# A change to a kernel

A Trainium2 kernel in raw Bass. Each change is traced through the code before it is run; then its result is given, and at the end why.

## The inputs

From the reference program:

~~~python
kernel_name = 'mk_macaron_d1_jaxref_r4_af1aa5'
~~~

The reference program's inputs, by name, type and shape:

~~~text
L0_attn_x: float32 [16, 1024, 256]
L0_attn_norm_w: float32 [256]
L0_attn_w_in: float32 [256, 1024]
L0_attn_conv_w: float32 [512, 1, 4]
L0_attn_conv_b: float32 [512]
L0_attn_w_x: float32 [512, 48]
L0_attn_w_dt: float32 [16, 512]
L0_attn_b_dt: float32 [512]
L0_attn_A_log: float32 [512, 16]
L0_attn_D: float32 [512]
L0_attn_w_out: float32 [512, 256]
L0_ffn_w_gate: float32 [704, 256]
L0_ffn_w_up: float32 [704, 256]
L0_ffn_w_down: float32 [256, 704]
~~~

## The kernel

This version passes the check below. Parts that the changes do not touch are left out, as marked.

~~~python
import concourse.bass as bass
from concourse import mybir
from contextlib import ExitStack
F32 = mybir.dt.float32
I32 = mybir.dt.int32
ALU = mybir.AluOpType
ACT = mybir.ActivationFunctionType
AX = mybir.AxisListType
P = 128
SEQS, L, D = 16, 1024, 256
DI, NS, TAPS = 512, 16, 4
RANK = 16
FF = 704
BLK = 16
SHARE = 0.92
KEPT = (1, 5)
H_HAND = 11
LEAD = 12
SIDE = (3,)
NT = L // P
KD = D // P
ND = DI // P
FK = -(-FF // P)
HALF = 512
LN_EPS = 1e-5
RMS_EPS = 2.0 ** -23
TO_STEP = float(2 ** 22)
SIXTH = 1.0 / 6.0
SIXTH_UP = (1.0 / 6.0) * (1.0 + 2.0 ** -22)
TINY = 1e-12
ROW_B, ROW_C, ROW_DT = 0, NS, 2 * NS
ROWS = 3 * NS
def blocks(ap):
    return ap.rearrange("p (a b) -> p a b", b=BLK)
def spread(ap, rows, n):
    return ap.unsqueeze(2).to_broadcast([rows, n, BLK])
def macaron_kernel(nc, x, norm_w, w_in, conv_w, conv_b, w_x, w_dt, b_dt, a_log, d_skip, w_out,
                   w_gate, w_up, w_down, out):
    ctx = ExitStack()
    with ctx:
        sb = lambda name, shape, dt=F32: ctx.enter_context(nc.sbuf_tensor(name, shape, dt))
        sem = lambda name: ctx.enter_context(nc.semaphore(name))
# ... lines 43 to 45 left out
        x_late = sb("x_late", [P, NT, D])
        xnT = sb("xnT", [P, KD, L])
        y = sb("y", [P, NT, DI])
        delta = sb("delta", [P, ND, L])
        du = sb("du", [P, ND, L])
        decay = sb("decay", [P, ND, L])
        drive = sb("drive", [P, ND, L])
        h = sb("h", [P, ND, L])
        bsb = sb("bsb", [P, 2, L])
        b_rows = nc.dram_tensor("b_rows", (NS, L), F32, kind="Internal").ap()
        csb = sb("csb", [P, NT, 2 * NS])
        xq2 = sb("xq2", [P, 2, D])
        xm2 = sb("xm2", [P, 2, D])
        th = sb("th", [P, FF])
        hq2 = sb("hq2", [P, 2, FF])
        hm2 = sb("hm2", [P, 2, FF])
        side = sb("side", [P, DI])
        kept = sb("kept", [P, len(KEPT), DI])
        xqT = sb("xqT", [P, KD, P])
        hqT = sb("hqT", [P, FK, P])
        wgu = sb("wgu", [P, KD, 2 * FF])
        wd = sb("wd", [P, FK, D])
        win = sb("win", [P, KD, 2 * DI])
        wx = sb("wx", [P, ND, ROWS])
        wdt = sb("wdt", [P, DI])
        wout = sb("wout", [P, ND, D])
        ident = sb("ident", [P, P])
        a_neg = sb("a_neg", [P, ND, NS])
        cw = sb("cw", [P, ND, TAPS])
        cb = sb("cb", [P, ND])
        dsk = sb("dsk", [P, ND])
        bdt = sb("bdt", [P, ND])
        nw = sb("nw", [P, KD])
        GROUPS = 3
        st = sb("st", [P, NT, 6])
        mv = sb("mv", [P, GROUPS, NT, 2])
        var_eps = sb("var_eps", [P, GROUPS, NT])
        rstd = sb("rstd", [P, GROUPS, NT])
        ssq = sb("ssq", [P, NT])
        ms_eps = sb("ms_eps", [P, NT])
        rrms = sb("rrms", [P, NT])
        m_half = sb("m_half", [P, NT])
        XB, HB = D // BLK, FF // BLK
        x_scale, xr = sb("x_scale", [P, 2, XB]), sb("x_inv", [P, XB])
        xa = sb("x_absmax", [P, XB])
        h_scale, hr = sb("h_scale", [P, 2, HB]), sb("h_inv", [P, HB])
        ha = sb("h_absmax", [P, HB])
        ps = ctx.enter_context(nc.psum_tensor("ps", [P, 8 * HALF], F32))
        bank = lambda k, n=1: ps[:, k * HALF:(k + n) * HALF]
        gu_ps = ps[:, 0:2 * FF]
        b3 = bank(3)
        names = """loaded stored prep_v prep_p prep_a prep_t
            stats_done rstd_done xl_done sq_done rr_done xn_done resid_done xnT_ps xnT_sb xs_ps
            tap0_done conv_done tanh_u_done u_done xd_ps xd_sb b_out b_in_even b_in_odd kept_read kept_sum kept_out cT_ps c_sb dt_ps
            dt_done e_step e_done ln_done sp_step sp_rest delta_done du_done ud_done udT_ps y_init
            decay_done drive_done scan_done hT_ps y_acc side_read side_sum
            tap_step xq_step x_magic_done x_round xq_done xqT_ps xqT_sb gu_done tanh_g_done h_done h_step
            q_done h_round hq_done hqT_ps hqT_sb down_ps ffn_done
            z_ps yT_ps tanh_z_done z_done f_done o_ps late_done stat_step""".split()
        S = {n: sem(n) for n in names}
        def clear_semaphores():
            every = list(S.values())
            with nc.Block() as block:
                @block.sync
                def _(sp):
                    for s in every[0::5]:
                        sp.sem_clear(s)
                @block.gpsimd
                def _(g):
                    for s in every[1::5]:
                        g.sem_clear(s)
                @block.scalar
                def _(a):
                    for s in every[2::5]:
                        a.sem_clear(s)
                @block.vector
                def _(v):
                    for s in every[3::5]:
                        v.sem_clear(s)
                @block.tensor
                def _(t):
                    for s in every[4::5]:
                        t.sem_clear(s)
        V, A, G, T = nc.vector, nc.scalar, nc.gpsimd, nc.tensor
        def grid_ops(src, dst, mag, absmax, scale, inv, rows, n):
            r = slice(0, rows)
            return [
                lambda: V.tensor_reduce(absmax[r], blocks(src), AX.X, ALU.max, apply_absolute_value=True),
                lambda: V.tensor_scalar(inv[r], absmax[r], SIXTH_UP, TINY, ALU.mult, ALU.max),
                lambda: V.reciprocal(inv[r], inv[r]),
                lambda: V.tensor_scalar(scale[r], absmax[r], SIXTH, TINY, ALU.mult, ALU.max),
                lambda: V.tensor_tensor(blocks(dst), blocks(src), spread(inv[r], rows, n), ALU.mult),
                lambda: V.tensor_scalar(mag.bitcast(I32), dst.bitcast(I32), 0x7F800000, 0x00400000,
                                        ALU.bitwise_and, ALU.bitwise_or),
                lambda: V.tensor_scalar(mag, mag, 1.5, TO_STEP, ALU.max, ALU.mult),
                lambda: V.tensor_tensor(dst, dst, mag, ALU.add),
                lambda: V.tensor_tensor(dst, dst, mag, ALU.subtract),
                lambda: V.tensor_tensor(blocks(dst), blocks(dst), spread(scale[r], rows, n), ALU.mult),
            ]
        n_full = FF // P
        rest = FF - n_full * P
        raw_g, raw_u = delta[:, 0:2, :], du[:, 0:2, :]
        raw_g = raw_g.rearrange("p a (b d) -> p (a b) d", d=D)
        raw_u = raw_u.rearrange("p a (b d) -> p (a b) d", d=D)
        raw_d = decay[:, 0:2, :][:, :, 0:FF]
        mag_w = drive[:, 0, 0:FF]
        tiles_w = []
        for i in range(n_full + (rest > 0)):
            rows = P if i < n_full else rest
            tiles_w.append((raw_g[0:rows, i, :], rows, [wgu[:, c, i * P:i * P + rows] for c in range(KD)], 0.5))
            tiles_w.append((raw_u[0:rows, i, :], rows, [wgu[:, c, FF + i * P:FF + i * P + rows] for c in range(KD)], 1.0))
        for i in range(D // P):
            tiles_w.append((raw_d[:, i, :], P, [wd[0:min(P, FF - k * P), k, i * P:(i + 1) * P] for k in range(FK)], 1.0))
        n_loads = [0]
        with nc.Block() as block:
            @block.sync
            def _(sp):
                def load(dst, src, **kw):
                    sp.dma_start(dst, src, **kw).then_inc(S["loaded"], 16)
                    n_loads[0] += 1
                for raw, w in ((raw_g, w_gate), (raw_u, w_up)):
                    load(raw[:, 0:n_full, :], w[0:n_full * P, :].rearrange("(i p) k -> p i k", p=P))
                    load(raw[0:rest, n_full, :], w[n_full * P:FF, :])
                load(raw_d, w_down.rearrange("(i p) k -> p i k", p=P))
                load(win[:, :, :], w_in.rearrange("(c p) n -> p c n", p=P))
                load(wout[:, :, :], w_out.rearrange("(c p) n -> p c n", p=P))
                wxv = w_x.rearrange("(c p) n -> p c n", p=P)
                load(drive[:, 1, 0:ND * 3 * NS].rearrange("p (c n) -> p c n", c=ND), wxv)
                load(wdt[ROW_DT:ROW_DT + RANK, :], w_dt)
                load(a_neg[:, :, :], a_log.rearrange("(c p) n -> p c n", p=P))
                load(cw[:, :, :], conv_w.rearrange("(c p) o k -> p c (o k)", p=P))
                for dst, v in ((cb, conv_b), (dsk, d_skip), (bdt, b_dt)):
                    load(dst[:, :], v.rearrange("(c p) -> p c", p=P), allow_slow_non_contiguous=True)
                load(nw[:, :], norm_w.rearrange("(c p) -> p c", p=P), allow_slow_non_contiguous=True)
                load(x_in[:, :, :], x[0].rearrange("(t p) d -> p t d", p=P))
                sp.wait_ge(S["loaded"], 16 * n_loads[0])
            @block.gpsimd
            def _(g):
                G.memset(m_half[:, :], -0.5)
                G.memset(wd[:, :, :], 0.0)
                G.memset(hqT[:, :, :], 0.0)
                G.memset(ident[:, :], 0.0).then_inc(S["prep_p"], 1)
                g.wait_ge(S["prep_p"], 1)
                G.affine_select(out=ident[:, :], in_=ident[:, :], compare_op=ALU.not_equal, fill=1.0,
                                base=0, pattern=[[-1, P]], channel_multiplier=1).then_inc(S["prep_p"], 1)
            @block.scalar
            def _(a):
                a.wait_ge(S["loaded"], 16 * n_loads[0])
                A.activation(a_neg[:, :, :], a_neg[:, :, :], ACT.Exp).then_inc(S["prep_a"], 1)
            @block.vector
            def _(v):
                done = 0
                def link(ins):
                    nonlocal done
                    done += 1
                    ins.then_inc(S["prep_v"], 1)
                    v.wait_ge(S["prep_v"], done)
                v.wait_ge(S["loaded"], 16 * n_loads[0])
                v.wait_ge(S["prep_p"], 2)
                link(V.tensor_scalar(cw[:, :, :], cw[:, :, :], 0.5, None, ALU.mult))
                link(V.tensor_scalar(cb[:, :], cb[:, :], 0.5, None, ALU.mult))
                link(V.tensor_scalar(win[:, :, DI:2 * DI], win[:, :, DI:2 * DI], 0.5, None, ALU.mult))
                wxr = drive[:, 1, 0:ND * 3 * NS].rearrange("p (c n) -> p c n", c=ND)
                link(V.tensor_copy(wx[:, :, ROW_B:ROW_B + 2 * NS], wxr[:, :, RANK:RANK + 2 * NS]))
                link(V.tensor_copy(wx[:, :, ROW_DT:ROW_DT + RANK], wxr[:, :, 0:RANK]))
                v.wait_ge(S["prep_a"], 1)
                link(V.tensor_scalar(a_neg[:, :, :], a_neg[:, :, :], -1.0, None, ALU.mult))
                turns = 0
                for raw, rows, dsts, factor in tiles_w:
                    n = raw.shape[-1]
                    for op in grid_ops(raw, raw, mag_w[0:rows, 0:n], ha[:, 0:n // BLK], h_scale[:, 0, 0:n // BLK],
                                       hr[:, 0:n // BLK], rows, n // BLK):
                        link(op())
                    for k, dst in enumerate(dsts):
                        turns += 1
                        v.wait_ge(S["prep_t"], turns)
                        kk = dst.shape[0]
                        link(V.tensor_scalar(dst, bank(k % 8)[0:kk, 0:rows], factor, None, ALU.mult))
            @block.tensor
            def _(t):
                t.wait_ge(S["prep_p"], 2)
                t.wait_ge(S["loaded"], 16 * n_loads[0])
                at = 3 + 2 + 1
                for raw, rows, dsts, factor in tiles_w:
                    at += 10
                    t.wait_ge(S["prep_v"], at)
                    for k, dst in enumerate(dsts):
                        kk = dst.shape[0]
                        T.transpose(bank(k % 8)[0:kk, 0:rows], raw[:, k * P:k * P + kk],
                                    ident[0:rows, 0:rows]).then_inc(S["prep_t"], 1)
                    at += len(dsts)
        clear_semaphores()
        MIX, FFN1, FFN2 = range(3)
        FFN_SRC = {FFN1: x_in, FFN2: x_late}
        FFN_DST = {FFN1: x_mid, FFN2: x_late}
        PAIR = [bank(4, 2), bank(6, 2)]
        xl = h[:, 0:2, :].rearrange("p a (b d) -> p (a b) d", d=D)
        xn = drive[:, 0:2, :].rearrange("p a (b d) -> p (a b) d", d=D)
        junk = delta[:, 0:2, :].rearrange("p a (b d) -> p (a b) d", d=D)
        u = decay
        dt_pair = lambda d: PAIR[(d + 1) % 2]
        def half(buffer, e):
            return buffer[:, e % ND, (e // ND) * HALF:(e // ND + 1) * HALF]
        def state(n):
            return (drive, h)[n % 2]
        def b_of(n):
            return bsb[:, (n + 1) % 2, :]
        def b_in(n):
            return S["b_in_odd" if n % 2 else "b_in_even"], 16 * (n // 2 + 1)
        def wide(d):
            return y[:, 2 * d:2 * d + 2, :].rearrange("p a b -> p (a b)")
        def seq_rows(b):
            s = x[b] if isinstance(b, int) else x[bass.ds(b, 1)].rearrange("o l d -> (o l) d")
            return s.rearrange("(t p) d -> p t d", p=P)
        def out_rows(b, tt):
            s = out[b] if isinstance(b, int) else out[bass.ds(b, 1)].rearrange("o l d -> (o l) d")
            return s[tt * P:(tt + 1) * P, :]
        X_COST = [200, 335, 80, 170, 80, 335, 200, 200, 0, 0, 0]
        H_COST = [800, 800, 800, 90, 350, 90, 800, 430, 430, 800, 800, 0]
        ROOM = dict(gate_up=1200, down=430, stats=0, layer_norm=0, tap=0, act_u=0, shift_dt=0, gated=0, late=0, skip_start=0, scan_0=2000,
                    rms_norm=7000, turn_in=928, first_in=6000, project_in=5460, tanh_u=1110, project_x=12000,
                    project_dt=4200, log=1000, softplus=1819, sum_start=595, first_feed=3000, scan=2000, state=1388,
                    accumulate=420, gate_z=2000, project_out=1500)
        GU_EDGES = [0, HALF, FF, 2 * HALF, 2 * FF]
        def ffn_steps(tiles):
            n = len(tiles)
            steps = []
            of = lambda i, name, *args, cost=0: steps.append((cost, name, i, *args)) if 0 <= i < n else None
            def x_all(i):
                if i < n and (i == 0 or tiles[i][0] != tiles[i - 1][0]):
                    steps.append((3500, "stats", tiles[i][0]))
                for k, c in enumerate(X_COST):
                    of(i, "x_step", k, cost=c)
            x_all(0)
            of(0, "x_turn")
            x_all(1)
            for k in range(4):
                of(0, "gate_up", k, cost=ROOM["gate_up"])
            for i in range(n + 2):
# ... lines 285 to 297 left out
                for k in range(3):
                    of(i - 1, "down", k, cost=ROOM["down"])
                of(i, "h_step", 10, cost=H_COST[10])
                of(i, "h_step", 11, cost=H_COST[11])
                x_all(i + 2)
                for k in range(3, FK):
                    of(i - 1, "down", k, cost=ROOM["down"])
            return steps
        def mixer_steps():
            steps = []
            add = lambda name, *args, room=0: steps.append((room, name, *args))
            add("stats", MIX, room=ROOM["stats"])
            for k in range(NT):
                add("layer_norm", k, room=ROOM["layer_norm"])
            add("rms_norm", room=ROOM["rms_norm"])
            for c in range(KD):
                add("turn_in", c, room=ROOM["turn_in"])
            add("keep_resid")
# ... lines 316 to 345 left out
            for n in range(2):
                for d in range(ND):
                    if n == 0:
                        add("decay", 0, d)
                    add("feed", n, d, room=ROOM["first_feed"] if n == 0 else 0)
            for n in range(NS + 1):
                for d in range(ND):
                    if n < NS:
                        add("scan", n, d, room=ROOM["scan" if n else "scan_0"])
                    if n + 1 < NS:
                        add("decay", n + 1, d)
                    if n:
                        for k in (2 * d, 2 * d + 1):
# ... lines 359 to 394 left out
        def merged(long, short, share):
            whole = sum(c for c, *_ in long) * share
            part = sum(c for c, *_ in short) or 1
            order, at, done, gone = [step[1:] for step in short[:LEAD]], LEAD, 0, 0
            for step in long:
                order.append(step[1:])
                gone += step[0]
                while at < len(short) and done * whole <= gone * part:
                    order.append(short[at][1:])
                    done += short[at][0]
                    at += 1
            return order + [step[1:] for step in short[at:]]
        by_vector = [k for k in range(NT) if k not in SIDE + KEPT]
        def sums(n, k, before=False):
            if k in KEPT:
                return S["kept_read"], len(KEPT) * n + KEPT.index(k) + 1
            if k in SIDE:
                return S["side_read" if before else "side_sum"], len(SIDE) * n + SIDE.index(k) + 1
            return S["y_acc"], len(by_vector) * n + by_vector.index(k) + 1
        def all_sums(wait):
            wait(S["y_acc"], len(by_vector) * NS)
            if SIDE:
                wait(S["side_sum"], len(SIDE) * NS)
            wait(S["kept_out"], len(KEPT))
        def take(order, parts):
            for name, *args in order:
                if name in parts:
                    parts[name](*args)
        def turn(mix, tiles, load_next, store_of):
# ... lines 424 to 428 left out
            with nc.Block() as block:
                @block.sync
                def _(sp):
                    def ffn_out(i):
                        which, tt = tiles[i]
                        if which == FFN2:
                            sp.wait_ge(S["ffn_done"], i + 1)
                            sp.dma_start(out_rows(store_of, tt), x_late[:, tt, :]).then_inc(S["stored"], 16)
                    def b_fetch(n):
                        if n == 0:
                            sp.wait_ge(S["xd_sb"], 1)
                            sp.dma_start(b_rows, bsb[ROW_B:ROW_B + NS, 0, :]).then_inc(S["b_out"], 16)
                            sp.wait_ge(S["b_out"], 16)
                        elif n == 1:
                            sp.wait_ge(S["c_sb"], 1)
                            sp.wait_ge(S["dt_ps"], ND)
                        else:
                            sp.wait_ge(S["drive_done"], ND * (n - 1))
                        sp.dma_start(b_of(n), b_rows[n].partition_broadcast(P)).then_inc(b_in(n)[0], 16)
                    take(order, dict(ffn_out=ffn_out, b_fetch=b_fetch))
                    if load_next is not None:
                        sp.wait_ge(S["ffn_done"], n_tiles)
                        sp.dma_start(x_in[:, :, :], seq_rows(load_next)).then_inc(S["loaded"], 16)
                        sp.wait_ge(S["loaded"], 16)
                    if n_store:
                        sp.wait_ge(S["stored"], 16 * n_store)
                @block.gpsimd
                def _(g):
                    def stats(grp):
                        k = place[grp]
                        g.wait_ge(S["stats_done"], k + 1)
                        G.tensor_scalar(var_eps[:, grp, :], mv[:, grp, :, 1], LN_EPS, None, ALU.add)\
                            .then_inc(S["rstd_done"], 1)
                        g.wait_ge(S["rstd_done"], 2 * k + 1)
                        G.tensor_tensor(rstd[:, grp, :], var_eps[:, grp, :], m_half[:, :], ALU.pow)\
                            .then_inc(S["rstd_done"], 1)
                    def rms_norm():
                        g.wait_ge(S["sq_done"], NT)
                        G.tensor_scalar(ms_eps[:, :], ssq[:, :], 1.0 / D, RMS_EPS, ALU.mult, ALU.add)\
                            .then_inc(S["rr_done"], 1)
                        g.wait_ge(S["rr_done"], 1)
                        G.tensor_tensor(rrms[:, :], ms_eps[:, :], m_half[:, :], ALU.pow).then_inc(S["rr_done"], 1)
                    def keep_resid():
                        for k in range(2):
                            hv = slice(k * NT // 2, (k + 1) * NT // 2)
                            G.tensor_tensor(resid[:, hv, :], x_mid[:, hv, :], xl[:, hv, :], ALU.add)\
                                .then_inc(S["resid_done"], 1)
                    def delta_u(d):
                        g.wait_ge(S["delta_done"], d + 1)
                        G.tensor_tensor(du[:, d, :], delta[:, d, :], u[:, d, :], ALU.mult).then_inc(S["du_done"], 1)
                    def feed(n, d):
                        if n == 0:
                            g.wait_ge(S["du_done"], d + 1)
                        elif n == 1:
                            g.wait_ge(S["udT_ps"], NT)
                        else:
                            g.wait_ge(S["hT_ps"], NT * (n - 1))
                        g.wait_ge(*b_in(n))
                        G.tensor_tensor(state(n)[:, d, :], du[:, d, :], b_of(n), ALU.mult)\
                            .then_inc(S["drive_done"], 1)
                    def softplus(d, k):
                        if k == 2:
                            g.wait_ge(S["sp_step"], 2 * d + 1)
                            G.tensor_tensor(drive[:, d, :], du[:, d, :], drive[:, d, :], ALU.subtract)\
                                .then_inc(S["sp_rest"], 1)
                        elif k == 3:
                            g.wait_ge(S["sp_rest"], d + 1)
                            g.wait_ge(S["sp_step"], 2 * d + 2)
                            G.tensor_tensor(delta[:, d, :], delta[:, d, :], drive[:, d, :], ALU.add)\
                                .then_inc(S["delta_done"], 1)
                    def accumulate(n, k):
                        if k in SIDE:
                            at = len(SIDE) * n + SIDE.index(k)
                            g.wait_ge(S["side_read"], at + 1)
                            if n:
                                g.wait_ge(*sums(n - 1, k))
                            else:
                                g.wait_ge(S["y_init"], NT)
                            G.tensor_tensor(y[:, k, :], y[:, k, :], side[:, :], ALU.add).then_inc(S["side_sum"], 1)
                    def x_step(i, k):
                        xq, xm = xq2[:, i % 2, :], xm2[:, i % 2, :]
                        if k == 8:
                            g.wait_ge(S["x_magic_done"], i + 1)
                            G.tensor_tensor(xq, xq, xm, ALU.add).then_inc(S["x_round"], 1)
                        elif k == 9:
                            g.wait_ge(S["x_round"], 2 * i + 1)
                            G.tensor_tensor(xq, xq, xm, ALU.subtract).then_inc(S["x_round"], 1)
                        elif k == 10:
                            g.wait_ge(S["x_round"], 2 * i + 2)
                            G.tensor_tensor(blocks(xq), blocks(xq), spread(x_scale[:, i % 2, :], P, XB), ALU.mult)\
                                .then_inc(S["xq_done"], 1)
                    def h_step(i, k):
# ... lines 521 to 523 left out
                        if H_HAND <= k < 11:
                            if k > H_HAND:
                                g.wait_ge(S["h_round"], (11 - H_HAND) * i + k - H_HAND)
                            G.tensor_tensor(hq, hq, mag, ALU.add if k == 9 else ALU.subtract).then_inc(S["h_round"], 1)
                        elif k == 11:
                            if H_HAND < 11:
# ... lines 530 to 536 left out
                def _(a):
                    def layer_norm(k):
                        a.wait_ge(S["xl_done"], k + 1)
                        A.activation(junk[:, k, :], xl[:, k, :], ACT.Square, accum_out=ssq[:, k:k + 1])\
                            .then_inc(S["sq_done"], 1)
                    def rms_norm():
                        a.wait_ge(S["rr_done"], 2)
                        for k in range(NT):
                            A.activation(xn[:, k, :], xl[:, k, :], ACT.Copy, scale=rrms[:, k:k + 1])\
                                .then_inc(S["xn_done"], 1)
                    def turn_in(c):
                        a.wait_ge(S["xnT_ps"], c + 1)
                        A.activation(xnT[:, c, :], PAIR[c], ACT.Copy, scale=nw[:, c:c + 1]).then_inc(S["xnT_sb"], 1)
                    def tap0(d):
                        a.wait_ge(S["xs_ps"], d + 1)
                        A.activation(drive[:, d, :], PAIR[d % 2], ACT.Identity, bias=cb[:, d:d + 1],
                                     scale=cw[:, d, TAPS - 1:TAPS]).then_inc(S["tap0_done"], 1)
                    def tanh_u(d):
                        a.wait_ge(S["conv_done"], d + 1)
                        A.activation(wide(d), drive[:, d, :], ACT.Tanh).then_inc(S["tanh_u_done"], 1)
                    def project_x():
                        a.wait_ge(S["xd_ps"], 1)
                        A.activation(bsb[0:ROWS, 0, :], PAIR[0][0:ROWS, :], ACT.Copy).then_inc(S["xd_sb"], 1)
                    def turn_c():
                        a.wait_ge(S["cT_ps"], 1)
                        A.activation(csb[:, :, :].rearrange("p t n -> p (t n)"), PAIR[1][:, 0:NT * 2 * NS], ACT.Copy)\
                            .then_inc(S["c_sb"], 1)
                    def shift_dt(d):
                        a.wait_ge(S["dt_done"], d + 1)
                        A.activation(du[:, d, :], delta[:, d, :], ACT.Abs).then_inc(S["e_step"], 1)
                        a.wait_ge(S["e_step"], d + 1)
                        A.activation(du[:, d, :], du[:, d, :], ACT.Exp, scale=-1.0).then_inc(S["e_done"], 1)
                    def log(d):
                        a.wait_ge(S["e_done"], d + 1)
                        A.activation(wide(d), du[:, d, :], ACT.Ln, bias=1.0).then_inc(S["ln_done"], 1)
                    def skip_start(d):
                        a.wait_ge(S["resid_done"], 2)
                        A.activation(h[:, d, :], u[:, d, :], ACT.Copy, scale=dsk[:, d:d + 1]).then_inc(S["ud_done"], 1)
                    def sum_start(k):
                        a.wait_ge(S["delta_done"], ND)
                        a.wait_ge(S["udT_ps"], k + 1)
                        to = kept[:, KEPT.index(k), :] if k in KEPT else y[:, k, :]
                        A.activation(to, bank(6 + k % 2), ACT.Copy).then_inc(S["y_init"], 1)
                    def decay_of(n, d):
                        if n == 0:
                            a.wait_ge(S["du_done"], d + 1)
                        else:
                            a.wait_ge(S["scan_done"], ND * (n - 1) + d + 1)
                        A.activation(decay[:, d, :], delta[:, d, :], ACT.Exp, scale=a_neg[:, d, n:n + 1])\
                            .then_inc(S["decay_done"], 1)
                    def accumulate(n, k):
                        if k in KEPT:
                            j = KEPT.index(k)
                            a.wait_ge(S["hT_ps"], NT * n + k + 1)
                            a.wait_ge(S["kept_sum"], len(KEPT) * n + j + 1)
                            A.activation(kept[:, j, :], bank(6 + k % 2), ACT.Copy, scale=csb[:, k, NS + n:NS + n + 1])\
                                .then_inc(S["kept_read"], 1)
                        elif k in SIDE:
                            at = len(SIDE) * n + SIDE.index(k)
                            a.wait_ge(S["hT_ps"], NT * n + k + 1)
                            if at:
                                a.wait_ge(S["side_sum"], at)
                            A.activation(side[:, :], bank(6 + k % 2), ACT.Copy, scale=csb[:, k, NS + n:NS + n + 1])\
                                .then_inc(S["side_read"], 1)
                    def keep_out():
                        a.wait_ge(S["kept_sum"], len(KEPT) * (NS + 1))
                        for j, k in enumerate(KEPT):
                            A.activation(y[:, k, :], bank(4 + j), ACT.Copy).then_inc(S["kept_out"], 1)
                    def project_z(e):
                        a.wait_ge(S["z_ps"], e + 1)
                        A.activation(half(delta, e), bank(4 + e % 2), ACT.Tanh).then_inc(S["tanh_z_done"], 1)
                    def x_turn(i):
                        a.wait_ge(S["xqT_ps"], i + 1)
                        A.activation(xqT[:, :, :].rearrange("p c t -> p (c t)"), b3[:, 0:KD * P], ACT.Copy)\
                            .then_inc(S["xqT_sb"], 1)
                    def gate_up(i, k):
                        if k == 3:
                            a.wait_ge(S["gu_done"], i + 1)
                            if i:
                                a.wait_ge(S["h_done"], i)
                            A.activation(th[:, :], gu_ps[:, 0:FF], ACT.Tanh).then_inc(S["tanh_g_done"], 1)
                    def h_turn(i):
                        a.wait_ge(S["hqT_ps"], 2 * i + 1)
                        A.activation(hqT[:, 0:4, :].rearrange("p c t -> p (c t)"), b3, ACT.Copy)\
                            .then_inc(S["hqT_sb"], 1)
                    def h_turn_rest(i):
                        a.wait_ge(S["hqT_ps"], 2 * i + 2)
                        A.activation(hqT[:, 4, :], b3[:, 0:P], ACT.Copy)
                        A.activation(hqT[0:FF - 5 * P, 5, :], b3[0:FF - 5 * P, P:2 * P], ACT.Copy)\
                            .then_inc(S["hqT_sb"], 1)
# ... lines 627 to 633 left out
                def _(t):
                    def turn_in(c):
                        t.wait_ge(S["xn_done"], NT)
                        for k in range(NT):
                            last = T.transpose(PAIR[c][:, k * P:(k + 1) * P], xn[:, k, c * P:(c + 1) * P], ident[:, :])
                        last.then_inc(S["xnT_ps"], 1)
                    def project_in(d):
                        t.wait_ge(S["xnT_sb"], KD)
                        if d >= 2:
                            t.wait_ge(S["conv_done"], d - 1)
                        for k in range(2):
                            for c in range(KD):
                                last = T.matmul(PAIR[d % 2][:, k * HALF:(k + 1) * HALF], win[:, c, d * P:(d + 1) * P],
                                                xnT[:, c, k * HALF:(k + 1) * HALF],
                                                start=(c == 0), stop=(c == KD - 1))
                        last.then_inc(S["xs_ps"], 1)
                    def project_x():
                        t.wait_ge(S["conv_done"], ND - 1)
                        for d in range(ND):
                            t.wait_ge(S["u_done"], d + 1)
                            for k in range(2):
                                last = T.matmul(PAIR[0][0:ROWS, k * HALF:(k + 1) * HALF], wx[:, d, :],
                                                u[:, d, k * HALF:(k + 1) * HALF],
                                                start=(d == 0), stop=(d == ND - 1))
                        last.then_inc(S["xd_ps"], 1)
                    def turn_c():
                        t.wait_ge(S["xd_sb"], 1)
                        t.wait_ge(S["conv_done"], ND)
                        for k in range(NT):
                            last = T.transpose(PAIR[1][:, k * 2 * NS:(k + 1) * 2 * NS],
                                               bsb[0:2 * NS, 0, k * P:(k + 1) * P], ident[0:2 * NS, 0:2 * NS])
                        last.then_inc(S["cT_ps"], 1)
                    def project_dt(d):
                        if d == 0:
                            t.wait_ge(S["xd_sb"], 1)
                            t.wait_ge(S["c_sb"], 1)
                        else:
                            t.wait_ge(S["dt_done"], d - 1)
                        for k in range(2):
                            last = T.matmul(dt_pair(d)[:, k * HALF:(k + 1) * HALF],
                                            wdt[ROW_DT:ROW_DT + RANK, d * P:(d + 1) * P],
                                            bsb[ROW_DT:ROW_DT + RANK, 0, k * HALF:(k + 1) * HALF],
                                            start=True, stop=True)
                        last.then_inc(S["dt_ps"], 1)
                    def sum_start(k):
                        t.wait_ge(S["ud_done"], ND)
                        t.wait_ge(S["dt_done"], ND)
                        if k >= 2:
                            t.wait_ge(S["y_init"], k - 1)
                        for d in range(ND):
                            last = T.transpose(bank(6 + k % 2)[:, d * P:(d + 1) * P],
                                               h[:, d, k * P:(k + 1) * P], ident[:, :])
                        last.then_inc(S["udT_ps"], 1)
                    def turn_h(n, k):
                        if n or k >= 2:
                            t.wait_ge(*sums(n if k >= 2 else n - 1, (k - 2) % NT, before=True))
                        else:
                            t.wait_ge(S["y_init"], NT)
                        for d in range(ND):
                            if k == 0:
                                t.wait_ge(S["scan_done"], ND * n + d + 1)
                            last = T.transpose(bank(6 + k % 2)[:, d * P:(d + 1) * P],
                                               state(n)[:, d, k * P:(k + 1) * P], ident[:, :])
                        last.then_inc(S["hT_ps"], 1)
                    def keep(n, k):
                        j = KEPT.index(k)
                        if n < 0:
                            t.wait_ge(S["y_init"], k + 1)
                        else:
                            t.wait_ge(S["kept_read"], len(KEPT) * n + j + 1)
                        T.matmul(bank(4 + j), ident[:, :], kept[:, j, :], start=(n < 0), stop=(n == NS - 1))\
                            .then_inc(S["kept_sum"], 1)
                    def project_z(e):
                        d, k = e % ND, e // ND
                        if e < 2:
                            t.wait_ge(S["kept_out"], len(KEPT))
                        elif e < ND + 2:
                            t.wait_ge(S["z_done"], e - 1)
                        else:
                            t.wait_ge(S["late_done"], e - ND - 1)
                        for c in range(KD):
                            last = T.matmul(bank(4 + e % 2), win[:, c, DI + d * P:DI + (d + 1) * P],
                                            xnT[:, c, k * HALF:(k + 1) * HALF],
                                            start=(c == 0), stop=(c == KD - 1))
                        last.then_inc(S["z_ps"], 1)
                    def turn_y(e):
                        d, k = e % ND, e // ND
                        if e < 2:
                            all_sums(t.wait_ge)
                        else:
                            t.wait_ge(S["f_done"], e - 1)
                        for j in range(NT // 2):
                            last = T.transpose(bank(6 + e % 2)[:, j * P:(j + 1) * P],
                                               y[:, k * NT // 2 + j, d * P:(d + 1) * P], ident[:, :])
                        last.then_inc(S["yT_ps"], 1)
                    def project_out(k2):
                        t.wait_ge(S["f_done"], ND if k2 < 2 else 2 * ND)
                        t.wait_ge(S["z_done"], ND + 1 + k2)
                        for k in (2 * k2, 2 * k2 + 1):
                            for d in range(ND):
                                last = T.matmul(bank(4 + k2 % 2)[:, (k % 2) * D:(k % 2 + 1) * D],
                                                du[:, d, k * P:(k + 1) * P], wout[:, d, :],
                                                start=(d == 0), stop=(d == ND - 1))
                        last.then_inc(S["o_ps"], 1)
                    def x_turn(i):
                        t.wait_ge(S["xq_done"], i + 1)
                        if i >= 3:
                            t.wait_ge(S["ffn_done"], i - 2)
                        for c in range(KD):
                            last = T.transpose(b3[:, c * P:(c + 1) * P], xq2[:, i % 2, c * P:(c + 1) * P], ident[:, :])
                        last.then_inc(S["xqT_ps"], 1)
                    def gate_up(i, k):
                        t.wait_ge(S["xqT_sb"], i + 1)
                        if i:
                            t.wait_ge(S["h_done"], i)
                        lo, hi = GU_EDGES[k:k + 2]
                        for c in range(KD):
                            last = T.matmul(gu_ps[:, lo:hi], xqT[:, c, :], wgu[:, c, lo:hi],
                                            start=(c == 0), stop=(c == KD - 1))
                        if k == 3:
                            last.then_inc(S["gu_done"], 1)
                    def h_turn(i):
                        t.wait_ge(S["hq_done"], i + 1)
                        t.wait_ge(S["xqT_sb"], min(i + 3, n_tiles))
                        if i:
                            t.wait_ge(S["ffn_done"], i)
                        hq = hq2[:, i % 2, :]
                        for c in range(4):
                            last = T.transpose(b3[:, c * P:(c + 1) * P], hq[:, c * P:(c + 1) * P], ident[:, :])
                        last.then_inc(S["hqT_ps"], 1)
                    def h_turn_rest(i):
                        t.wait_ge(S["hqT_sb"], 2 * i + 1)
                        hq = hq2[:, i % 2, :]
                        T.transpose(b3[:, 0:P], hq[:, 4 * P:5 * P], ident[:, :])
                        T.transpose(b3[0:FF - 5 * P, P:2 * P], hq[:, 5 * P:FF], ident[:, :])\
                            .then_inc(S["hqT_ps"], 1)
                    def down(i, k):
                        if k == 0:
                            t.wait_ge(S["hqT_sb"], 2 * i + 2)
                            t.wait_ge(S["xqT_sb"], min(i + 3, n_tiles))
                        kk = min(P, FF - k * P)
                        ins = T.matmul(b3[:, D:2 * D], hqT[0:kk, k, :], wd[0:kk, k, :],
                                       start=(k == 0), stop=(k == FK - 1))
                        if k == FK - 1:
                            ins.then_inc(S["down_ps"], 1)
# ... lines 779 to 783 left out
                def _(v):
                    counts = {}
                    def chain(name, ins):
                        counts[name] = counts.get(name, 0) + 1
                        ins.then_inc(S[name], 1)
                        return counts[name]
                    def stats(grp):
                        if place[grp]:
                            v.wait_ge(S["stats_done"], place[grp])
                        for j in range(NT):
                            last = V.bn_stats(st[:, j, :], src_of[grp][:, j, :])
                        v.wait_ge(S["stat_step"], chain("stat_step", last))
                        for j in range(NT):
                            last = V.bn_aggr(mv[:, grp, j, :], st[:, j, :])
                        last.then_inc(S["stats_done"], 1)
                    def layer_norm(k):
                        v.wait_ge(S["rstd_done"], 2 * place[MIX] + 2)
                        v.wait_ge(S["stats_done"], place[MIX] + 1)
                        V.tensor_scalar(xl[:, k, :], x_mid[:, k, :], mv[:, MIX, k, 0:1], rstd[:, MIX, k:k + 1],
                                        ALU.subtract, ALU.mult).then_inc(S["xl_done"], 1)
                    def tap(d, j):
                        if j == 1:
# ... lines 806 to 816 left out
                    def act_u(d):
                        v.wait_ge(S["tanh_u_done"], d + 1)
                        V.scalar_tensor_tensor(u[:, d, :], wide(d), 1.0, drive[:, d, :], ALU.add, ALU.mult)\
                            .then_inc(S["u_done"], 1)
                    def shift_dt(d):
                        v.wait_ge(S["dt_ps"], d + 1)
                        V.tensor_scalar(delta[:, d, :], dt_pair(d), bdt[:, d:d + 1], bdt[:, d:d + 1],
                                        ALU.add, ALU.add).then_inc(S["dt_done"], 1)
                    def softplus(d, k):
                        if k == 0:
                            v.wait_ge(S["e_done"], d + 1)
                            chain("sp_step", V.tensor_scalar(drive[:, d, :], du[:, d, :], 1.0, -1.0, ALU.add, ALU.add))
                        elif k == 1:
                            v.wait_ge(S["ln_done"], d + 1)
                            chain("sp_step", V.scalar_tensor_tensor(delta[:, d, :], delta[:, d, :], 0.0, wide(d),
                                                                    ALU.max, ALU.add))
                    def scan(n, d):
                        v.wait_ge(S["decay_done"], ND * n + d + 1)
                        v.wait_ge(S["drive_done"], ND * n + d + 1)
                        V.tensor_tensor_scan(state(n)[:, d, :], decay[:, d, :], state(n)[:, d, :], 0.0,
                                             ALU.mult, ALU.add).then_inc(S["scan_done"], 1)
                    def accumulate(n, k):
                        if k in SIDE + KEPT:
                            return
                        v.wait_ge(S["hT_ps"], NT * n + k + 1)
                        if n:
                            v.wait_ge(*sums(n - 1, k))
                        V.scalar_tensor_tensor(y[:, k, :], bank(6 + k % 2), csb[:, k, NS + n:NS + n + 1],
                                               y[:, k, :], ALU.mult, ALU.add).then_inc(S["y_acc"], 1)
                    def gate_z(e):
                        v.wait_ge(S["tanh_z_done"], e + 1)
                        V.scalar_tensor_tensor(half(delta, e), half(delta, e), 1.0, bank(4 + e % 2),
                                               ALU.add, ALU.mult).then_inc(S["z_done"], 1)
                    def gated(e):
                        v.wait_ge(S["z_done"], e + 1)
                        v.wait_ge(S["yT_ps"], e + 1)
                        V.tensor_tensor(half(du, e), half(delta, e), bank(6 + e % 2), ALU.mult)\
                            .then_inc(S["f_done"], 1)
                    def late(k):
                        if k == 0 and n_store:
                            v.wait_ge(S["stored"], 16 * n_store)
                        v.wait_ge(S["o_ps"], k + 1)
                        V.tensor_tensor(x_late[:, 2 * k:2 * k + 2, :].rearrange("p a d -> p (a d)"),
                                        resid[:, 2 * k:2 * k + 2, :].rearrange("p a d -> p (a d)"),
                                        bank(4 + k % 2), ALU.add).then_inc(S["late_done"], 1)
                    def x_step(i, k):
                        grp, tt = tiles[i]
# ... lines 864 to 879 left out
                    def h_step(i, k):
# ... lines 881 to 889 left out
                        elif k == 1:
                            v.wait_ge(S["h_step"], counts["h_step"])
                            V.tensor_tensor(hm, hm, gu_ps[:, FF:2 * FF], ALU.mult).then_inc(S["h_done"], 1)
                        elif k < H_HAND:
                            if k == 2:
# ... lines 895 to 906 left out
                    def ffn_out(i):
                        grp, tt = tiles[i]
                        v.wait_ge(S["down_ps"], i + 1)
                        if mix and grp == FFN1:
                            v.wait_ge(S["resid_done"], 2)
                        V.scalar_tensor_tensor(FFN_DST[grp][:, tt, :], b3[:, D:2 * D], 0.5,
                                               FFN_SRC[grp][:, tt, :], ALU.mult, ALU.add)\
                            .then_inc(S["ffn_done"], 1)
# ... lines 915 to 927 left out
_INS = ["L0_attn_x", "L0_attn_norm_w", "L0_attn_w_in", "L0_attn_conv_w", "L0_attn_conv_b", "L0_attn_w_x",
        "L0_attn_w_dt", "L0_attn_b_dt", "L0_attn_A_log", "L0_attn_D", "L0_attn_w_out", "L0_ffn_w_gate",
        "L0_ffn_w_up", "L0_ffn_w_down"]
def kernel(**inputs):
# ... lines 932 to 936 left out
    for name in _INS:
        a = np.ascontiguousarray(inputs[name])
        arrays[f"in_{name}"] = a
        args.append(nc.dram_tensor(f"in_{name}", a.shape, mybir.dt.from_np(a.dtype), kind="ExternalInput").ap())
    args.append(nc.dram_tensor("out_0", (SEQS, L, D), F32, kind="ExternalOutput").ap())
# ... lines 942 to 945 left out
~~~

## The check

Each version is built for the chip and then run in the instruction-level simulator with its race detector on. The run must end, and the outputs must be finite and agree with the reference within bounds. A version can fail by a data race, a semaphore race, a deadlock, NaN or inf, wrong values, a read of memory that it has not written, or a refusal by the build. The simulator fills memory that was never written with NaN and refuses most reads of bytes that still belong to an earlier tile. The race detector takes semaphore waits and drains, with what follows from them, as order. Queue order serves between TensorE's matmuls and transposes, except in the row-tile case below; on another engine it does not order a compute instruction's write after an earlier compute instruction's read, whatever the distance. It also counts as data races, when nothing orders them, two engines on one PSUM bank and 32-partition quadrant, reads included; two matmuls from different row tiles of one tiling mode into one bank and quadrant; and two Pool instructions in which different Q7 cores both read or both write the same 16 partitions, the cores being counted from each operand's start partition. A wait on an engine's compute instruction covers its earlier compute instructions. Most reads of SBUF or PSUM bytes last written under another tensor's name are refused, padding included.

## Change 1, to the kernel above

~~~diff
--- before.py
+++ after.py
@@ -94,7 +94,7 @@
         bank = lambda k, n=1: ps[:, k * HALF:(k + n) * HALF]
         gu_ps = ps[:, 0:2 * FF]
         b3 = bank(3)
-        names = """loaded stored prep_v prep_p prep_a prep_t
+        names = """loaded stored prep_v prep_p prep_a prep_t prep_e gate_in up_in down_in
             stats_done rstd_done xl_done sq_done rr_done xn_done resid_done xnT_ps xnT_sb xs_ps
             tap0_done conv_done tanh_u_done u_done xd_ps xd_sb b_out b_in_even b_in_odd kept_read kept_sum kept_out cT_ps c_sb dt_ps
             dt_done e_step e_done ln_done sp_step sp_rest delta_done du_done ud_done udT_ps y_init
@@ -144,29 +144,26 @@
             ]
         n_full = FF // P
         rest = FF - n_full * P
-        raw_g, raw_u = delta[:, 0:2, :], du[:, 0:2, :]
-        raw_g = raw_g.rearrange("p a (b d) -> p (a b) d", d=D)
-        raw_u = raw_u.rearrange("p a (b d) -> p (a b) d", d=D)
-        raw_d = decay[:, 0:2, :][:, :, 0:FF]
-        mag_w = drive[:, 0, 0:FF]
-        tiles_w = []
-        for i in range(n_full + (rest > 0)):
-            rows = P if i < n_full else rest
-            tiles_w.append((raw_g[0:rows, i, :], rows, [wgu[:, c, i * P:i * P + rows] for c in range(KD)], 0.5))
-            tiles_w.append((raw_u[0:rows, i, :], rows, [wgu[:, c, FF + i * P:FF + i * P + rows] for c in range(KD)], 1.0))
-        for i in range(D // P):
-            tiles_w.append((raw_d[:, i, :], P, [wd[0:min(P, FF - k * P), k, i * P:(i + 1) * P] for k in range(FK)], 1.0))
+        flat = lambda buffer: buffer[:, :, :].rearrange("p a b -> p (a b)")
+        FG, FD = (n_full + (rest > 0)) * D, D // P * FF
+        raws = {"gate": flat(delta)[:, 0:FG], "up": flat(du)[:, 0:FG], "down": flat(decay)[:, 0:FD]}
+        w_tile = lambda name, i: raws[name][:, i * D:(i + 1) * D]
+        mag_w = flat(y)[:, 0:FG]
+        scales_w = [flat(y)[:, FG + k * FG // BLK:FG + (k + 1) * FG // BLK] for k in range(3)]
+        GU_W = {"gate": (0, 0, 0.5), "up": (4, FF, 1.0)}
         n_loads = [0]
         with nc.Block() as block:
             @block.sync
             def _(sp):
+                for name, w in (("gate", w_gate), ("up", w_up)):
+                    sp.dma_start(raws[name][:, 0:n_full * D].rearrange("p (i k) -> p i k", k=D),
+                                 w[0:n_full * P, :].rearrange("(i p) k -> p i k", p=P)).then_inc(S[name + "_in"], 16)
+                    sp.dma_start(w_tile(name, n_full)[0:rest, :], w[n_full * P:FF, :]).then_inc(S[name + "_in"], 16)
+                sp.dma_start(raws["down"].rearrange("p (i k) -> p i k", k=FF),
+                             w_down.rearrange("(i p) k -> p i k", p=P)).then_inc(S["down_in"], 16)
                 def load(dst, src, **kw):
                     sp.dma_start(dst, src, **kw).then_inc(S["loaded"], 16)
                     n_loads[0] += 1
-                for raw, w in ((raw_g, w_gate), (raw_u, w_up)):
-                    load(raw[:, 0:n_full, :], w[0:n_full * P, :].rearrange("(i p) k -> p i k", p=P))
-                    load(raw[0:rest, n_full, :], w[n_full * P:FF, :])
-                load(raw_d, w_down.rearrange("(i p) k -> p i k", p=P))
                 load(win[:, :, :], w_in.rearrange("(c p) n -> p c n", p=P))
                 load(wout[:, :, :], w_out.rearrange("(c p) n -> p c n", p=P))
                 wxv = w_x.rearrange("(c p) n -> p c n", p=P)
@@ -181,15 +178,26 @@
                 sp.wait_ge(S["loaded"], 16 * n_loads[0])
             @block.gpsimd
             def _(g):
+                G.memset(w_tile("gate", n_full)[rest:P, :], 0.0)
+                G.memset(w_tile("up", n_full)[rest:P, :], 0.0).then_inc(S["prep_p"], 1)
+                g.wait_ge(S["prep_p"], 1)
                 G.memset(m_half[:, :], -0.5)
                 G.memset(wd[:, :, :], 0.0)
                 G.memset(hqT[:, :, :], 0.0)
                 G.memset(ident[:, :], 0.0).then_inc(S["prep_p"], 1)
-                g.wait_ge(S["prep_p"], 1)
+                g.wait_ge(S["prep_p"], 2)
                 G.affine_select(out=ident[:, :], in_=ident[:, :], compare_op=ALU.not_equal, fill=1.0,
                                 base=0, pattern=[[-1, P]], channel_multiplier=1).then_inc(S["prep_p"], 1)
             @block.scalar
             def _(a):
+                for g, (name, (at, to, factor)) in enumerate(GU_W.items()):
+                    a.wait_ge(S["prep_t"], g + 1)
+                    for c in range(KD):
+                        A.activation(wgu[:, c, to:to + FF], ps[:, (at + 2 * c) * HALF:(at + 2 * c) * HALF + FF],
+                                     ACT.Copy, scale=factor).then_inc(S["prep_e"], 1)
+                a.wait_ge(S["prep_t"], 3)
+                A.activation(wd[:, 0:FK - 1, :].rearrange("p k d -> p (k d)"), ps[:, 0:(FK - 1) * D], ACT.Copy)
+                A.activation(wd[0:rest, FK - 1, :], ps[0:rest, (FK - 1) * D:FK * D], ACT.Copy)
                 a.wait_ge(S["loaded"], 16 * n_loads[0])
                 A.activation(a_neg[:, :, :], a_neg[:, :, :], ACT.Exp).then_inc(S["prep_a"], 1)
             @block.vector
@@ -200,8 +208,14 @@
                     done += 1
                     ins.then_inc(S["prep_v"], 1)
                     v.wait_ge(S["prep_v"], done)
+                v.wait_ge(S["prep_p"], 3)
+                for name, raw in raws.items():
+                    n = raw.shape[-1]
+                    v.wait_ge(S[name + "_in"], 16 if name == "down" else 32)
+                    for op in grid_ops(raw, raw, mag_w[:, 0:n], *[q[:, 0:n // BLK] for q in (
+                            scales_w[0], scales_w[1], scales_w[2])], P, n // BLK):
+                        link(op())
                 v.wait_ge(S["loaded"], 16 * n_loads[0])
-                v.wait_ge(S["prep_p"], 2)
                 link(V.tensor_scalar(cw[:, :, :], cw[:, :, :], 0.5, None, ALU.mult))
                 link(V.tensor_scalar(cb[:, :], cb[:, :], 0.5, None, ALU.mult))
                 link(V.tensor_scalar(win[:, :, DI:2 * DI], win[:, :, DI:2 * DI], 0.5, None, ALU.mult))
@@ -210,30 +224,27 @@
                 link(V.tensor_copy(wx[:, :, ROW_DT:ROW_DT + RANK], wxr[:, :, 0:RANK]))
                 v.wait_ge(S["prep_a"], 1)
                 link(V.tensor_scalar(a_neg[:, :, :], a_neg[:, :, :], -1.0, None, ALU.mult))
-                turns = 0
-                for raw, rows, dsts, factor in tiles_w:
-                    n = raw.shape[-1]
-                    for op in grid_ops(raw, raw, mag_w[0:rows, 0:n], ha[:, 0:n // BLK], h_scale[:, 0, 0:n // BLK],
-                                       hr[:, 0:n // BLK], rows, n // BLK):
-                        link(op())
-                    for k, dst in enumerate(dsts):
-                        turns += 1
-                        v.wait_ge(S["prep_t"], turns)
-                        kk = dst.shape[0]
-                        link(V.tensor_scalar(dst, bank(k % 8)[0:kk, 0:rows], factor, None, ALU.mult))
             @block.tensor
             def _(t):
-                t.wait_ge(S["prep_p"], 2)
-                t.wait_ge(S["loaded"], 16 * n_loads[0])
-                at = 3 + 2 + 1
-                for raw, rows, dsts, factor in tiles_w:
-                    at += 10
-                    t.wait_ge(S["prep_v"], at)
-                    for k, dst in enumerate(dsts):
-                        kk = dst.shape[0]
-                        T.transpose(bank(k % 8)[0:kk, 0:rows], raw[:, k * P:k * P + kk],
-                                    ident[0:rows, 0:rows]).then_inc(S["prep_t"], 1)
-                    at += len(dsts)
+                t.wait_ge(S["prep_p"], 3)
+                grid_steps = 10
+                for g, (name, (at, to, factor)) in enumerate(GU_W.items()):
+                    t.wait_ge(S["prep_v"], grid_steps * (g + 1))
+                    for c in range(KD):
+                        for i in range(FK):
+                            rows = min(P, FF - i * P)
+                            lo = (at + 2 * c) * HALF + i * P
+                            last = T.transpose(ps[:, lo:lo + rows], w_tile(name, i)[0:rows, c * P:(c + 1) * P],
+                                               ident[0:rows, 0:rows])
+                    last.then_inc(S["prep_t"], 1)
+                t.wait_ge(S["prep_v"], grid_steps * 3)
+                t.wait_ge(S["prep_e"], KD)
+                for k in range(FK):
+                    kk = min(P, FF - k * P)
+                    for i in range(D // P):
+                        last = T.transpose(ps[0:kk, k * D + i * P:k * D + (i + 1) * P],
+                                           raws["down"][:, i * FF + k * P:i * FF + k * P + kk], ident[:, :])
+                last.then_inc(S["prep_t"], 1)
         clear_semaphores()
         MIX, FFN1, FFN2 = range(3)
         FFN_SRC = {FFN1: x_in, FFN2: x_late}
~~~

### Trace

1. Hunks in order.
 - Names: `prep_e`, `gate_in`, `up_in` and `down_in` are added. They shift which engine clears which semaphore.
 - Staging: the raw weights become flat views of `delta`, `du` and `decay`. Magnitude and scales move from `drive`, `ha`, `h_scale` and `hr` into `y`.
 - Sync: five weight DMAs move onto three new semaphores and run first.
 - Gpsimd: two memsets of partitions 64..127 and one more wait; `prep_p` now ends at 3.
 - Scalar: evacuates PSUM into `wgu` and `wd`, with `prep_e` and `prep_t`.
 - Vector: three whole-weight grid passes run before the other preparation; the PSUM copies are removed.
 - Tensor: transposes are grouped into PSUM column ranges, with new thresholds.

2. Sizes. FF=704, `n_full`=5, `rest`=64, FK=6. `FG` = 6*256 = 1536 and `FD` = 2*704 = 1408. `flat(delta)`, `flat(du)`, `flat(decay)` and `flat(y)` each hold 4096 columns. `FG + k * FG // BLK` is 1536 + 96k, so the scales are 1536..1632, ..1728 and ..1824. `mag_w` is 0..1536. Nothing overlaps and nothing leaves its buffer. SBUF does not grow. The names total 79, below the 256 semaphores on the core, of which some are reserved.

3. Do blocks of 16 still fall inside one weight row? Gate and up tiles start at multiples of 256, which is 16 blocks. The down tiles start at 0 and 704 = 44 blocks. Each block therefore holds the same 16 elements of one row as before, with n = 96, 96 and 88. The arguments `scales_w[0], scales_w[1], scales_w[2]` fill absmax, scale and inv, three separate ranges. Grouping is unchanged.

4. Who writes the bytes the grid reads? For gate, DMA one fills columns 0..1280 on all partitions. DMA two fills 1280..1536 on partitions 0..63. `G.memset(w_tile("gate", n_full)[rest:P, :], 0.0)` fills partitions 64..127 of those columns. Up is the same. Down is 2 x 704, fully loaded. Vector waits `prep_p` >= 3 and `gate_in` >= 32. Two DMAs share that semaphore, but 32 is the full total, so no partial count can meet it. `down_in` expects 16 from one DMA. All reads are covered.

5. Do the padded zeros make NaN? absmax 0 gives inv = max(0, 1e-12), reciprocal 1e12, and 0 * 1e12 = 0. The magnitude bits become 0x00400000, and `ALU.max` with 1.5 lifts that. Add and subtract leave 0. The values are finite, and the transposes read only `[0:rows]` with rows 64 there.

6. Pool instructions. The check counts cores from each operand's start partition, so a memset starting at 64 puts core 0 on partitions 64..79, while `G.memset(m_half...)` puts core 4 there. Is that a race? Both padding memsets start at 64 and use the same cores. Between them and `m_half` stands `g.wait_ge(S["prep_p"], 1)`, met by the up memset's increment, which also covers the gate memset before it. Closed. Then the ident memset increments to 2, the wait is for 2, and `affine_select` makes 3. Vector and Tensor both wait for 3.

7. Vector chain. Each op goes through `link`, so in-place steps and the reuse of `mag_w` and the scales across gate, up and down all have a completed wait. `grid_ops` has 10 entries, so `prep_v` reaches 10, 20 and 30, which matches `grid_steps * (g + 1)` and `grid_steps * 3`. After 10, Vector never writes the gate view again in this block, so Tensor reading it while Vector works on up touches different buffers. Inputs of two-source ops all start at partition 0.

8. Tensor, gate: `lo = (at + 2 * c) * HALF + i * P`. For c=0, i=0..5 gives 0, 128, 256, 384, 512 and 640, the last 64 wide. For c=1 it begins at 1024. Up has `at`=4, beginning at 2048 and 3072. The last end is 3072+704 = 3776 < 4096. No single output crosses a 512-column bank. Each output is `[128, rows]` from `[rows, 128]` with `ident[0:rows, 0:rows]`, so shapes agree.

9. Row tiles. In bank 1, i=4 has K=128 and i=5 has K=64. The check names different row tiles of one tiling mode. All of these start at row 0, a 64-row and a 128-row operand are not two row tiles of one mode, and the columns are disjoint. No accumulation crosses them, so clearing of has_written bits by a transpose (the Trainium skill's "PSUM — Partial Sum Buffer" clears bits, not data) costs nothing.

10. Down transposes: `k * D + i * P` runs 0, 128, 256, up to 5*256+128 = 1408, ending at 1536, so banks 0..2. Before them come `prep_v` >= 30 and `prep_e` >= 2. Scalar's first two increments are the gate c=0 and c=1 copies, the readers of banks 0..3. At that time Scalar may be reading up in banks 4..7. While Tensor writes up in 4..7, Scalar reads only 0..3, and it starts up only at `prep_t` >= 2. No bank is shared.

11. Scalar reads. Gate and up: 704 columns on 128 partitions, all written, into `wgu[:, c, to:to + FF]`, factor 0.5 for gate and 1.0 for up, as before. Down: `ps[:, 0:1280]` covers k=0..4 on all partitions. k=5 writes partitions 0..63 of 1280..1536, exactly what the second copy reads. Column k*256+i*128 lands at `wd[:, k, i*128]`, the old destination. ScalarE may read PSUM, and 1280 is below its 4K PSUM limit.

12. `wd` is also zeroed by Pool. Is that memset ordered before Scalar's write? It precedes the `affine_select` that gives `prep_p` 3, Tensor waits for 3 before any transpose, and Scalar waits `prep_t` >= 3. Ordered. The two `wd` copies carry no increment, but the `Exp` after them raises `prep_a`, on which Vector waits; that wait covers earlier Scalar instructions.

13. Deadlock? Grids need only DMAs and Pool. Tensor gate needs `prep_v` 10, Scalar needs `prep_t` 1, Tensor down needs `prep_e` 2 and `prep_v` 30, Scalar needs `prep_t` 3, then `Exp`, and Vector waits for `prep_a` only after its grids. There is no cycle.

14. Clears. `prep_e` ends at 4 with nobody waiting for 4, but its increments precede the `Exp` whose `prep_a` Vector awaits. `gate_in`, `up_in` and `down_in` are waited to their totals, and `prep_t` 3 is waited by Scalar. The list strides in `clear_semaphores` still reach every name.

15. The remaining preparation reads `drive[:, 1, ...]`, still loaded under `loaded` and no longer beside any staging in `drive`. Left-out lines (partly h_step, x_step and others) are not guessed at; the printed writers of `y`, `delta`, `du` and `decay` all come in later blocks.

16. No fault was found. The riskiest new accesses are the padding memsets at partition 64, closed by `g.wait_ge(S["prep_p"], 1)`, and the reuse of banks 0..2 for down, closed by `t.wait_ge(S["prep_e"], KD)`. The forecast is a pass.

Verdict before the run: it passes the check (chance of passing: 89 in 100).

### Result

The version passed the check.

## Why change 1 passed

A near version failed with a data race:

~~~text
RaceCondition: Serialization hazard (Pool instruction with Q7 core 0 writing SBUF partitions 64-79 then Pool instruction with Q7 core 4 writing SBUF partitions 64-79): the earlier instruction is Pool instruction #6 and engine Pool is only synchronized with Pool instructions through #4 when the current instruction issues; two Q7 cores both reading, or both writing, the same 16 SBUF partitions at the same time can corrupt data and hang the Pool engine (seen on trn2 hardware). Make the Pool engine wait for the earlier instruction's completion before it issues the current one.
Earlier instruction:
I-72 :  PL Memset out=[dt.float32@du_set+263424:[[4096, 64], [1, 256]]] mode=Const constant=0 
[cut]
~~~

From that version to this one:

~~~diff
--- before.py
+++ after.py
@@ -180,10 +180,11 @@
             def _(g):
                 G.memset(w_tile("gate", n_full)[rest:P, :], 0.0)
-                G.memset(w_tile("up", n_full)[rest:P, :], 0.0)
+                G.memset(w_tile("up", n_full)[rest:P, :], 0.0).then_inc(S["prep_p"], 1)
+                g.wait_ge(S["prep_p"], 1)
                 G.memset(m_half[:, :], -0.5)
                 G.memset(wd[:, :, :], 0.0)
                 G.memset(hqT[:, :, :], 0.0)
                 G.memset(ident[:, :], 0.0).then_inc(S["prep_p"], 1)
-                g.wait_ge(S["prep_p"], 1)
+                g.wait_ge(S["prep_p"], 2)
                 G.affine_select(out=ident[:, :], in_=ident[:, :], compare_op=ALU.not_equal, fill=1.0,
                                 base=0, pattern=[[-1, P]], channel_multiplier=1).then_inc(S["prep_p"], 1)
@@ -208,5 +209,5 @@
                     ins.then_inc(S["prep_v"], 1)
                     v.wait_ge(S["prep_v"], done)
-                v.wait_ge(S["prep_p"], 2)
+                v.wait_ge(S["prep_p"], 3)
                 for name, raw in raws.items():
                     n = raw.shape[-1]
@@ -226,5 +227,5 @@
             @block.tensor
             def _(t):
-                t.wait_ge(S["prep_p"], 2)
+                t.wait_ge(S["prep_p"], 3)
                 grid_steps = 10
                 for g, (name, (at, to, factor)) in enumerate(GU_W.items()):
~~~

The easiest place to break was the Pool queue. The memsets of `w_tile("gate", n_full)[rest:P, :]` and `w_tile("up", n_full)[rest:P, :]` start at partition 64, so core 0 writes partitions 64-79. `G.memset(m_half[:, :], -0.5)` starts at partition 0, so core 4 writes those same partitions.

The check's rule, repeated by the message, is that two Q7 cores must not both write the same 16 partitions unless a completion wait or an explicit drain separates the instructions. The operands need not share bytes. The message calls this a hazard seen on trn2 hardware, and the Trainium skill's "GPSIMD Engine Reference" says consecutive Pool instructions are no barrier between cores.

The near version had no increment on the `up` memset and no wait between it and the `m_half` memset; its first Pool wait came only after the ident memset. The message names I-72, the memset with output `du_set`, as the earlier instruction. The later one is cut off and is likely the `m_half` memset. Here `.then_inc(S["prep_p"], 1)` on the `up` memset, followed by `g.wait_ge(S["prep_p"], 1)`, completes both padding memsets before `m_half` issues. The two padding memsets use the same cores, so they need no wait between them. The ident memset then brings the count to 2, and `g.wait_ge(S["prep_p"], 2)` still guards `affine_select`.

The trace in hindsight. Step 6 decided it: it counted cores from each start partition and found the wait that closes the pair. The near run confirms that this hazard is real to the checker.

Step 15 is false as worded: "the printed writers of `y`, `delta`, `du` and `decay` all come in later blocks". In this same block the five weight DMAs, the two padding memsets and the three grid passes write those buffers; steps 3, 4 and 7 covered those writes.

The pass settles for the simulator the doubts over the 64-row transposes in step 9, bank reuse in step 10 and the uncounted `wd` copies in step 12. Step 15 set left-out lines aside without guessing.

To carry over. When Pool instructions with different start partitions are added next to each other, count the Q7 cores from each operand's start, and look for a completion wait or an explicit drain wherever different cores write the same 16 partitions, even if the tensors differ.
